# A change to a kernel

A Trainium2 kernel in raw Bass. Each change is traced through the code before it is run; then its result is given, and at the end why.

## The reference

~~~python
import numpy as np
import jax
import jax.numpy as jnp
def _softmax(x, axis=-1):
    return jax.nn.softmax(x, axis=axis)
def _gelu(x):
    return jax.nn.gelu(x, approximate=True)
def _silu(x):
    return jax.nn.silu(x)
def _sigmoid(x):
    return jax.nn.sigmoid(x)
def _layernorm(x, axis=-1, eps=1e-05):
    m = jnp.mean(x, axis=axis, keepdims=True)
    v = jnp.var(x, axis=axis, keepdims=True)
    return (x - m) / jnp.sqrt(v + eps)
def _scatter_add(tgt, idx, src, axis=0):
    return tgt.at[idx].add(src)
def _segment_sum(src, seg, n):
    return jax.ops.segment_sum(src, seg, n)
kernel_name = 'mk_rec_standalone_d1_rec_r8_078547'
def setup_inputs(seed: int=0):
    np.random.seed(seed)
    _w = jnp.asarray
    def _rec_inputs():
        import jax
        import jax.numpy as jnp
        _rk = jax.random.key(seed)
        r_inputs = -4.11716e-05 + 1 * jax.random.normal(jax.random.fold_in(_rk, 1), (2048, 64, 256), jnp.float32)
        return r_inputs
    r_inputs = _rec_inputs()
    def _L0_rec_setup():
        import jax, jax.numpy as jnp
        import numpy as np
        B, N, D = (1024, 64, 256)
        key = jax.random.key(seed)
        inputs = jax.random.normal(key, (B, N, D), dtype=jnp.float32)
        return {'inputs': inputs}
    _L0_rec_all = _L0_rec_setup()
    _L0_rec_in = {k: v for k, v in _L0_rec_all.items() if k in ()}
    del _L0_rec_all
    return {'r_inputs': r_inputs}
def reference(r_inputs):
    import jax
    import jax.numpy as jnp
    def _L0_rec_ref(inputs):
        import jax, jax.numpy as jnp
        import numpy as np
        B, N, D = (1024, 64, 256)
        Z = jnp.einsum('bnd,bmd->bnm', inputs, inputs)
        n = inputs.shape[1]
        li, lj = jnp.tril_indices(n, k=-1)
        return Z[:, li, lj]
    y = _L0_rec_ref(r_inputs)
    return y
_drawn_inputs = setup_inputs
def setup_inputs(seed=0):
    import zlib
    import numpy as np
    out = dict(_drawn_inputs(seed))
    spreads = {}
    factors = {}
    for name, (base, spread) in spreads.items():
        noise = np.random.default_rng([zlib.crc32(name.encode()), seed]).standard_normal(out[name].shape)
        drawn = base * np.exp(spread * noise) if base else spread * noise
        out[name] = jnp.asarray(drawn.astype(out[name].dtype))
    for name, factor in factors.items():
        out[name] = (out[name] * factor).astype(out[name].dtype)
    return out
~~~

## The kernel

This version passes the check below.

~~~python
from contextlib import ExitStack
import concourse.bass as bass
from concourse import mybir
F32 = mybir.dt.float32
PARTS = 128
HALF = PARTS // 2
BLOCK = 32
QUADRANTS = PARTS // BLOCK
SIDES = 2
def first_column(i):
    return i * (i - 1) // 2
def gram_lower_triangle(nc: bass.Bass, x: bass.AP, y: bass.AP):
    BATCHES, ROWS, DIM = x.shape
    PACKED = y.shape[1]
    JOINED = ROWS // BLOCK
    CHUNKS = DIM // BLOCK
    SLOTS = 2
    TILE = QUADRANTS * SIDES * SLOTS
    TILES = BATCHES // TILE
    PER_SIDE = QUADRANTS * SLOTS
    IN_RING = 8
    RING = 3
    BANKS = 4
    ARRAY_TILES = QUADRANTS * SIDES
    BEFORE_LOOP = TILES % RING
    LATE_CHUNK = CHUNKS - 2
    GROUP_TILES = 8
    GROUP = GROUP_TILES * TILE
    GROUPS = TILES // GROUP_TILES
    KEPT = GROUP // SIDES
    RUNS = KEPT // BLOCK
    PIECES = 4
    PIECE = ROWS // PIECES
    PIECE_LAG = GROUP_TILES + 2
    STORE_LAG = PIECE_LAG + 2 * PIECES + 2 + IN_RING
    x_pairs = x.rearrange("b (i r) d -> (b i) (r d)", r=JOINED)
    with ExitStack() as stack:
        def sbuf(name, shape):
            return stack.enter_context(nc.sbuf_tensor(name, shape, F32))
        def semaphore(name):
            return stack.enter_context(nc.semaphore(name))
        x_in = sbuf("x_in", [PARTS, IN_RING, SIDES * SLOTS, JOINED * DIM])
        x_turned = sbuf("x_turned", [PARTS, RING, SIDES * SLOTS, CHUNKS, ROWS])
        products = sbuf("products", [PARTS, 2, ROWS, KEPT])
        row_halves = sbuf("row_halves", [PARTS, ROWS, RUNS, BLOCK])
        packed_rows = sbuf("packed_rows", [PARTS, 2, RUNS, PACKED])
        banks = [stack.enter_context(nc.psum_tensor(f"slot_banks{s}", [PARTS, BANKS, 8, ROWS], F32))
                 for s in range(SLOTS)]
        loaded = [semaphore(f"loaded{k}") for k in range(IN_RING)]
        turned = [semaphore(f"turned{j}") for j in range(RING)]
        multiplied = [semaphore(f"slot_multiplied{s}") for s in range(SLOTS)]
        kept = [[semaphore(f"kept{j}_{s}") for s in range(SLOTS)] for j in range(RING)]
        rows_turned = semaphore("rows_turned")
        packed_home = semaphore("packed_home")
        packed_across = semaphore("packed_across")
        stored = [semaphore(f"stored{b}") for b in range(2)]
        block = stack.enter_context(nc.Block())
        turned_ahead = [RING if j >= BEFORE_LOOP else 0 for j in range(RING)]
        kept_ahead = [(turned_ahead[j], RING if j + 1 >= BEFORE_LOOP else 0) for j in range(RING)]
        def turned_value(t):
            return turned_ahead[t % RING] + (t // RING + 1) * RING
        def kept_value(t, slot):
            return kept_ahead[t % RING][slot] + (t // RING + 1) * RING
        @block.sync
        def _(sync):
            def load(t):
                k = t % IN_RING
                if t >= IN_RING:
                    sync.wait_ge(turned[(t - IN_RING) % RING], turned_value(t - IN_RING))
                sync.dma_start(x_in[:, k], x_pairs[t * TILE * BLOCK:(t + 1) * TILE * BLOCK].rearrange(
                    "(k p) e -> p k e", p=PARTS)).then_inc(loaded[k], 16)
            def store(group):
                buffer = group % 2
                sync.wait_ge(packed_home, (group + 1) * PIECES)
                sync.wait_ge(packed_across, (group + 1) * (PIECES // 2))
                for run in range(RUNS):
                    first = group * GROUP + run * BLOCK * SIDES
                    rows = y[first:first + BLOCK * SIDES].rearrange("(t s u) c -> s t u c", s=SIDES, u=PER_SIDE)
                    for side in range(SIDES):
                        sync.dma_start(rows[side], packed_rows[side * HALF:side * HALF + BLOCK, buffer, run]).then_inc(
                            stored[buffer], 16)
            for t in range(TILES):
                load(t)
                group, behind = divmod(t - STORE_LAG, GROUP_TILES)
                if group >= 0 and behind == 0:
                    store(group)
            for group in range((TILES - 1 - STORE_LAG) // GROUP_TILES + 1, GROUPS):
                store(group)
            for b in range(2):
                sync.wait_ge(stored[b], (GROUPS - b + 1) // 2 * SIDES * RUNS * 16)
        @block.gpsimd
        def _(pool):
            for j in range(RING):
                if turned_ahead[j]:
                    pool.sem_inc(turned[j], turned_ahead[j])
                for slot in range(SLOTS):
                    if kept_ahead[j][slot]:
                        pool.sem_inc(kept[j][slot], kept_ahead[j][slot])
            for group in range(GROUPS):
                buffer = group % 2
                if group >= 2:
                    pool.wait_ge(stored[buffer], group // 2 * SIDES * RUNS * 16)
                for piece in range(PIECES // 2, PIECES):
                    pool.wait_ge(rows_turned, group * PIECES + piece + 1)
                    for i in range(max(BLOCK + 1, piece * PIECE), (piece + 1) * PIECE):
                        for side in range(SIDES):
                            first = side * HALF
                            last = nc.gpsimd.tensor_copy(
                                packed_rows[first:first + BLOCK, buffer, :,
                                            first_column(i) + BLOCK:first_column(i) + i],
                                row_halves[first + BLOCK:first + HALF, i, :, 0:i - BLOCK])
                    last.then_inc(packed_across, 1)
        @block.vector
        def _(dve):
            def turn(t):
                k, j = t % IN_RING, t % RING
                dve.wait_ge(loaded[k], (t // IN_RING + 1) * 16)
                if t >= RING:
                    dve.wait_ge(multiplied[SLOTS - 1], (t - RING + 1) * ARRAY_TILES)
                nc.vector.transpose(
                    x_turned[:, j].rearrange("p k c (i r) -> p k r c i", r=JOINED),
                    x_in[:, k].rearrange("p k (r c d) -> p k r c d", r=JOINED, c=CHUNKS)).then_inc(turned[j], RING)
            def turn_rows(group, piece):
                rows = slice(piece * PIECE, (piece + 1) * PIECE)
                if piece == 0:
                    last = (group + 1) * GROUP_TILES - 1
                    dve.wait_ge(kept[last % RING][SLOTS - 1], kept_value(last, SLOTS - 1))
                if group > 0:
                    dve.wait_ge(packed_home, (group - 1) * PIECES + piece + 1)
                    if piece >= PIECES // 2:
                        dve.wait_ge(packed_across, (group - 1) * (PIECES // 2) + piece - PIECES // 2 + 1)
                nc.vector.transpose(
                    row_halves[:, rows].rearrange("p i h j -> p (i h) j"),
                    products[:, group % 2, rows, :].rearrange("p i (h q) -> p (i h) q", q=BLOCK)).then_inc(
                    rows_turned, 1)
            for t in range(TILES):
                turn(t)
                group, behind = divmod(t - PIECE_LAG, GROUP_TILES)
                if group >= 0 and behind % 2 == 0:
                    turn_rows(group, behind // 2)
            for n in range((TILES - 1 - PIECE_LAG) // 2 + 1, GROUPS * PIECES):
                turn_rows(n // PIECES, n % PIECES)
        @block.tensor
        def _(pe):
            def multiply(j, step, first_of_all=False):
                pe.wait_ge(turned[j], step)
                for slot in range(SLOTS):
                    if slot > 0 and not first_of_all:
                        pe.wait_ge(kept[(j - 1) % RING][slot], step)
                    for c in range(CHUNKS):
                        if slot == SLOTS - 1 and c == LATE_CHUNK:
                            pe.wait_ge(kept[j][0], step)
                        for g in range(QUADRANTS):
                            for side in range(SIDES):
                                rows = x_turned[g * BLOCK:(g + 1) * BLOCK, j, side * SLOTS + slot, c, :]
                                done = nc.tensor.matmul(
                                    banks[slot][side * HALF:(side + 1) * HALF, g, 0, :], rows, rows,
                                    start=c == 0, stop=c == CHUNKS - 1)
                                if c == CHUNKS - 1:
                                    done.then_inc(multiplied[slot], 1)
            for t in range(BEFORE_LOOP):
                multiply(t, RING, first_of_all=t == 0)
            laps = TILES // RING
            with pe.Fori(2 * RING, (laps + 2) * RING, RING) as step:
                for n in range(RING):
                    multiply((BEFORE_LOOP + n) % RING, step)
        @block.scalar
        def _(act):
            def keep(t, slot):
                group, in_group = divmod(t, GROUP_TILES)
                if group >= 2 and in_group == 0 and slot == 0:
                    act.wait_ge(rows_turned, (group - 1) * PIECES)
                act.wait_ge(multiplied[slot], (t + 1) * ARRAY_TILES)
                first = in_group * PER_SIDE + slot * QUADRANTS
                nc.scalar.copy(products[:, group % 2, :, first:first + QUADRANTS],
                               banks[slot][:, :, 0, :].rearrange("p g i -> p i g")).then_inc(kept[t % RING][slot], RING)
            def pack(n, quarter):
                group, piece = divmod(n, PIECES)
                buffer = group % 2
                if piece == 0 and quarter == 0 and group >= 2:
                    act.wait_ge(stored[buffer], group // 2 * SIDES * RUNS * 16)
                if quarter == 0:
                    act.wait_ge(rows_turned, n + 1)
                first = piece * PIECE + quarter * (PIECE // 4)
                for i in range(max(1, first), first + PIECE // 4):
                    at = first_column(i)
                    if i < BLOCK:
                        last = nc.scalar.copy(packed_rows[:, buffer, :, at:at + i], row_halves[:, i, :, 0:i])
                    elif i % 2 == 0:
                        two = packed_rows[:, buffer, :, at:at + 2 * i].rearrange("p h (w c) -> p h w c", w=2)
                        last = nc.scalar.copy(two[:, :, :, 0:BLOCK],
                                              row_halves[:, i:i + 2].rearrange("p w h j -> p h w j"))
                if quarter == 3:
                    last.then_inc(packed_home, 1)
            behind = 0
            for t in range(TILES):
                for slot in range(SLOTS):
                    keep(t, slot)
                    if 2 * t + slot > 2 * PIECE_LAG:
                        pack(behind // 4, behind % 4)
                        behind += 1
            for n in range(behind, GROUPS * PIECES * 4):
                pack(n // 4, n % 4)
def kernel(r_inputs):
    import numpy as np
    from concourse import bacc
    from concourse.bass_utils import run_bass_kernel_spmd
    x = np.ascontiguousarray(r_inputs)
    batches, rows, _ = x.shape
    nc = bacc.Bacc("TRN2", target_bir_lowering=False, num_devices=1)
    x_dram = nc.dram_tensor("x_dram", x.shape, F32, kind="ExternalInput").ap()
    y_dram = nc.dram_tensor("y_dram", (batches, rows * (rows - 1) // 2), F32, kind="ExternalOutput").ap()
    gram_lower_triangle(nc, x_dram, y_dram)
    result = run_bass_kernel_spmd(nc, [{"x_dram": x}], core_ids=[0])
    return result.results[0]["y_dram"]
~~~

## The check

Each version is built for the chip and then run in the instruction-level simulator with its race detector on. The run must end, and the outputs must be finite and agree with the reference within bounds. A version can fail by a data race, a semaphore race, a deadlock, NaN or inf, wrong values, a read of memory that it has not written, or a refusal by the build. The simulator fills memory that was never written with NaN and refuses most reads of bytes that still belong to an earlier tile. The race detector takes semaphore waits and drains, with what follows from them, as order. Queue order serves between TensorE's matmuls and transposes, except in the row-tile case below; on another engine it does not order a compute instruction's write after an earlier compute instruction's read, whatever the distance. It also counts as data races, when nothing orders them, two engines on one PSUM bank and 32-partition quadrant, reads included; two matmuls from different row tiles of one tiling mode into one bank and quadrant; and two Pool instructions in which different Q7 cores both read or both write the same 16 partitions, the cores being counted from each operand's start partition. A wait on an engine's compute instruction covers its earlier compute instructions. Most reads of SBUF or PSUM bytes last written under another tensor's name are refused, padding included.

## Change 1, to the kernel above

~~~diff
--- before.py
+++ after.py
@@ -15,24 +15,31 @@
     JOINED = ROWS // BLOCK
     CHUNKS = DIM // BLOCK
     SLOTS = 2
-    TILE = QUADRANTS * SIDES * SLOTS
+    PER_SIDE = QUADRANTS * SLOTS
+    TILE = SIDES * PER_SIDE
     TILES = BATCHES // TILE
-    PER_SIDE = QUADRANTS * SLOTS
     IN_RING = 8
-    RING = 3
+    ARRAY_TILES = QUADRANTS * SIDES
+    LAP = 3
+    LAPS = -(-TILES // LAP)
+    BLANK = LAPS * LAP - TILES
+    SETS = 2
+    SET_SLOTS = LAP * SLOTS // SETS
     BANKS = 4
-    ARRAY_TILES = QUADRANTS * SIDES
-    BEFORE_LOOP = TILES % RING
-    LATE_CHUNK = CHUNKS - 2
     GROUP_TILES = 8
+    GROUP_SLOTS = GROUP_TILES * SLOTS
     GROUP = GROUP_TILES * TILE
     GROUPS = TILES // GROUP_TILES
     KEPT = GROUP // SIDES
     RUNS = KEPT // BLOCK
+    KEPT_RING = 3
     PIECES = 4
+    LONG_PIECES = PIECES // 2
     PIECE = ROWS // PIECES
-    PIECE_LAG = GROUP_TILES + 2
-    STORE_LAG = PIECE_LAG + 2 * PIECES + 2 + IN_RING
+    PIECE_LAG = GROUP_TILES + 3
+    PACK_LAG = 2 * PIECE_LAG + 1
+    STORE_LAG = PIECE_LAG + 2 * PIECES + 3 + IN_RING
+    STORES = SIDES * 16
     x_pairs = x.rearrange("b (i r) d -> (b i) (r d)", r=JOINED)
     with ExitStack() as stack:
         def sbuf(name, shape):
@@ -40,167 +47,208 @@
         def semaphore(name):
             return stack.enter_context(nc.semaphore(name))
         x_in = sbuf("x_in", [PARTS, IN_RING, SIDES * SLOTS, JOINED * DIM])
-        x_turned = sbuf("x_turned", [PARTS, RING, SIDES * SLOTS, CHUNKS, ROWS])
-        products = sbuf("products", [PARTS, 2, ROWS, KEPT])
+        x_turned = sbuf("x_turned", [PARTS, LAP, SIDES * SLOTS, CHUNKS, ROWS])
+        products = sbuf("products", [PARTS, KEPT_RING, ROWS, KEPT])
         row_halves = sbuf("row_halves", [PARTS, ROWS, RUNS, BLOCK])
         packed_rows = sbuf("packed_rows", [PARTS, 2, RUNS, PACKED])
-        banks = [stack.enter_context(nc.psum_tensor(f"slot_banks{s}", [PARTS, BANKS, 8, ROWS], F32))
-                 for s in range(SLOTS)]
+        bank_sets = [stack.enter_context(nc.psum_tensor(f"bank_set{s}", [PARTS, BANKS, 8, ROWS], F32))
+                     for s in range(SETS)]
         loaded = [semaphore(f"loaded{k}") for k in range(IN_RING)]
-        turned = [semaphore(f"turned{j}") for j in range(RING)]
-        multiplied = [semaphore(f"slot_multiplied{s}") for s in range(SLOTS)]
-        kept = [[semaphore(f"kept{j}_{s}") for s in range(SLOTS)] for j in range(RING)]
+        turned = [semaphore(f"turned{j}") for j in range(LAP)]
+        kept = [semaphore(f"set_kept{s}") for s in range(SETS)]
+        tile_multiplied = [semaphore(f"tile_multiplied{j}") for j in range(LAP)]
+        half_multiplied = semaphore("half_multiplied")
         rows_turned = semaphore("rows_turned")
         packed_home = semaphore("packed_home")
         packed_across = semaphore("packed_across")
+        last_carried = semaphore("last_carried")
+        last_packed = semaphore("last_packed")
         stored = [semaphore(f"stored{b}") for b in range(2)]
         block = stack.enter_context(nc.Block())
-        turned_ahead = [RING if j >= BEFORE_LOOP else 0 for j in range(RING)]
-        kept_ahead = [(turned_ahead[j], RING if j + 1 >= BEFORE_LOOP else 0) for j in range(RING)]
-        def turned_value(t):
-            return turned_ahead[t % RING] + (t // RING + 1) * RING
-        def kept_value(t, slot):
-            return kept_ahead[t % RING][slot] + (t // RING + 1) * RING
+        def place(t):
+            return divmod(t + BLANK, LAP)
+        def piece_rows(piece):
+            return slice(ROWS - (piece + 1) * PIECE, ROWS - piece * PIECE)
+        def wait_packed_free(engine, group):
+            if group >= 2:
+                engine.wait_ge(stored[group % 2], group // 2 * STORES)
+        def pack_short(copy, group, i):
+            at = first_column(i)
+            return copy(packed_rows[:, group % 2, :, at:at + i], row_halves[:, i, :, 0:i])
+        def pack_long_pair(copy, group, i):
+            at = first_column(i)
+            two = packed_rows[:, group % 2, :, at:at + 2 * i].rearrange("p h (w c) -> p h w c", w=2)
+            return copy(two[:, :, :, 0:BLOCK], row_halves[:, i:i + 2].rearrange("p w h j -> p h w j"))
+        def carry_across(copy, group, i, side):
+            first, at = side * HALF, first_column(i)
+            return copy(packed_rows[first:first + BLOCK, group % 2, :, at + BLOCK:at + i],
+                        row_halves[first + BLOCK:first + HALF, i, :, 0:i - BLOCK])
         @block.sync
         def _(sync):
             def load(t):
                 k = t % IN_RING
                 if t >= IN_RING:
-                    sync.wait_ge(turned[(t - IN_RING) % RING], turned_value(t - IN_RING))
-                sync.dma_start(x_in[:, k], x_pairs[t * TILE * BLOCK:(t + 1) * TILE * BLOCK].rearrange(
-                    "(k p) e -> p k e", p=PARTS)).then_inc(loaded[k], 16)
-            def store(group):
-                buffer = group % 2
+                    lap, j = place(t - IN_RING)
+                    sync.wait_ge(turned[j], (lap + 1) * LAP)
+                elif t >= 2:
+                    sync.wait_ge(loaded[t - 1], 16)
+                group, in_group = divmod(t, GROUP_TILES)
+                for side in range(SIDES):
+                    first = (group * GROUP + side * KEPT + in_group * PER_SIDE) * BLOCK
+                    sync.dma_start(x_in[:, k, side * SLOTS:(side + 1) * SLOTS],
+                                   x_pairs[first:first + PER_SIDE * BLOCK].rearrange("(k p) e -> p k e", p=PARTS)
+                                   ).then_inc(loaded[k], 16)
+            def store(group, columns):
+                for side in range(SIDES):
+                    first = group * GROUP + side * KEPT
+                    sync.dma_start(y[first:first + KEPT, columns].rearrange("(h q) c -> q h c", q=BLOCK),
+                                   packed_rows[side * HALF:side * HALF + BLOCK, group % 2, :, columns]).then_inc(
+                        stored[group % 2], 16)
+            def store_whole(group):
                 sync.wait_ge(packed_home, (group + 1) * PIECES)
-                sync.wait_ge(packed_across, (group + 1) * (PIECES // 2))
-                for run in range(RUNS):
-                    first = group * GROUP + run * BLOCK * SIDES
-                    rows = y[first:first + BLOCK * SIDES].rearrange("(t s u) c -> s t u c", s=SIDES, u=PER_SIDE)
-                    for side in range(SIDES):
-                        sync.dma_start(rows[side], packed_rows[side * HALF:side * HALF + BLOCK, buffer, run]).then_inc(
-                            stored[buffer], 16)
+                sync.wait_ge(packed_across, (group + 1) * LONG_PIECES)
+                store(group, slice(0, PACKED))
             for t in range(TILES):
                 load(t)
                 group, behind = divmod(t - STORE_LAG, GROUP_TILES)
                 if group >= 0 and behind == 0:
-                    store(group)
-            for group in range((TILES - 1 - STORE_LAG) // GROUP_TILES + 1, GROUPS):
-                store(group)
+                    store_whole(group)
+            for group in range((TILES - 1 - STORE_LAG) // GROUP_TILES + 1, GROUPS - 1):
+                store_whole(group)
+            group, long_rows = GROUPS - 1, first_column(BLOCK)
+            sync.wait_ge(packed_home, group * PIECES + LONG_PIECES)
+            sync.wait_ge(packed_across, (group + 1) * LONG_PIECES)
+            sync.wait_ge(last_carried, 1)
+            store(group, slice(long_rows, PACKED))
+            sync.wait_ge(packed_home, GROUPS * PIECES - 1)
+            sync.wait_ge(last_packed, 1)
+            store(group, slice(0, long_rows))
             for b in range(2):
-                sync.wait_ge(stored[b], (GROUPS - b + 1) // 2 * SIDES * RUNS * 16)
+                groups = (GROUPS - b + 1) // 2
+                sync.wait_ge(stored[b], (groups + (1 if group % 2 == b else 0)) * STORES)
         @block.gpsimd
         def _(pool):
-            for j in range(RING):
-                if turned_ahead[j]:
-                    pool.sem_inc(turned[j], turned_ahead[j])
-                for slot in range(SLOTS):
-                    if kept_ahead[j][slot]:
-                        pool.sem_inc(kept[j][slot], kept_ahead[j][slot])
+            pool.sem_inc(kept[1], LAP)
             for group in range(GROUPS):
-                buffer = group % 2
-                if group >= 2:
-                    pool.wait_ge(stored[buffer], group // 2 * SIDES * RUNS * 16)
-                for piece in range(PIECES // 2, PIECES):
+                last_group = group == GROUPS - 1
+                wait_packed_free(pool, group)
+                for piece in range(LONG_PIECES):
                     pool.wait_ge(rows_turned, group * PIECES + piece + 1)
-                    for i in range(max(BLOCK + 1, piece * PIECE), (piece + 1) * PIECE):
-                        for side in range(SIDES):
-                            first = side * HALF
-                            last = nc.gpsimd.tensor_copy(
-                                packed_rows[first:first + BLOCK, buffer, :,
-                                            first_column(i) + BLOCK:first_column(i) + i],
-                                row_halves[first + BLOCK:first + HALF, i, :, 0:i - BLOCK])
+                    rows = piece_rows(piece)
+                    for i in range(max(BLOCK + 1, rows.start), rows.stop):
+                        for side in range(1 if last_group else SIDES):
+                            last = carry_across(nc.gpsimd.tensor_copy, group, i, side)
                     last.then_inc(packed_across, 1)
+            pool.wait_ge(rows_turned, GROUPS * PIECES)
+            rows = piece_rows(PIECES - 1)
+            for i in range(1, rows.stop):
+                last = pack_short(nc.gpsimd.tensor_copy, GROUPS - 1, i)
+            last.then_inc(last_packed, 1)
         @block.vector
         def _(dve):
             def turn(t):
-                k, j = t % IN_RING, t % RING
-                dve.wait_ge(loaded[k], (t // IN_RING + 1) * 16)
-                if t >= RING:
-                    dve.wait_ge(multiplied[SLOTS - 1], (t - RING + 1) * ARRAY_TILES)
+                k, (lap, j) = t % IN_RING, place(t)
+                dve.wait_ge(loaded[k], (t // IN_RING + 1) * (SIDES * 16))
+                if lap > 0:
+                    dve.wait_ge(tile_multiplied[j], lap * ARRAY_TILES)
                 nc.vector.transpose(
                     x_turned[:, j].rearrange("p k c (i r) -> p k r c i", r=JOINED),
-                    x_in[:, k].rearrange("p k (r c d) -> p k r c d", r=JOINED, c=CHUNKS)).then_inc(turned[j], RING)
-            def turn_rows(group, piece):
-                rows = slice(piece * PIECE, (piece + 1) * PIECE)
+                    x_in[:, k].rearrange("p k (r c d) -> p k r c d", r=JOINED, c=CHUNKS)).then_inc(turned[j], LAP)
+            def turn_rows(n):
+                group, piece = divmod(n, PIECES)
+                rows = piece_rows(piece)
                 if piece == 0:
-                    last = (group + 1) * GROUP_TILES - 1
-                    dve.wait_ge(kept[last % RING][SLOTS - 1], kept_value(last, SLOTS - 1))
+                    lap, s = divmod(((group + 1) * GROUP_SLOTS - 1 + BLANK * SLOTS) // SET_SLOTS, SETS)
+                    dve.wait_ge(kept[s], (lap + 1 + s) * LAP)
                 if group > 0:
-                    dve.wait_ge(packed_home, (group - 1) * PIECES + piece + 1)
-                    if piece >= PIECES // 2:
-                        dve.wait_ge(packed_across, (group - 1) * (PIECES // 2) + piece - PIECES // 2 + 1)
+                    dve.wait_ge(packed_home, n - PIECES + 1)
+                    if piece < LONG_PIECES:
+                        dve.wait_ge(packed_across, (group - 1) * LONG_PIECES + piece + 1)
                 nc.vector.transpose(
                     row_halves[:, rows].rearrange("p i h j -> p (i h) j"),
-                    products[:, group % 2, rows, :].rearrange("p i (h q) -> p (i h) q", q=BLOCK)).then_inc(
+                    products[:, group % KEPT_RING, rows, :].rearrange("p i (h q) -> p (i h) q", q=BLOCK)).then_inc(
                     rows_turned, 1)
+            for j in range(BLANK):
+                nc.vector.memset(x_turned[:, j], 0.0).then_inc(turned[j], LAP)
+            turned_rows = 0
             for t in range(TILES):
                 turn(t)
-                group, behind = divmod(t - PIECE_LAG, GROUP_TILES)
-                if group >= 0 and behind % 2 == 0:
-                    turn_rows(group, behind // 2)
-            for n in range((TILES - 1 - PIECE_LAG) // 2 + 1, GROUPS * PIECES):
-                turn_rows(n // PIECES, n % PIECES)
+                if t >= PIECE_LAG and (t - PIECE_LAG) % 2 == 0:
+                    turn_rows(turned_rows)
+                    turned_rows += 1
+            for n in range(turned_rows, GROUPS * PIECES):
+                turn_rows(n)
+            wait_packed_free(dve, GROUPS - 1)
+            dve.wait_ge(rows_turned, (GROUPS - 1) * PIECES + LONG_PIECES)
+            for i in range(BLOCK + 1, ROWS):
+                last = carry_across(nc.vector.tensor_copy, GROUPS - 1, i, 1)
+            last.then_inc(last_carried, 1)
         @block.tensor
         def _(pe):
-            def multiply(j, step, first_of_all=False):
+            def multiply(j, step):
                 pe.wait_ge(turned[j], step)
                 for slot in range(SLOTS):
-                    if slot > 0 and not first_of_all:
-                        pe.wait_ge(kept[(j - 1) % RING][slot], step)
+                    s, at = divmod(j * SLOTS + slot, SET_SLOTS)
+                    if s == 1 and at == 0:
+                        pe.wait_ge(kept[1], step)
                     for c in range(CHUNKS):
-                        if slot == SLOTS - 1 and c == LATE_CHUNK:
-                            pe.wait_ge(kept[j][0], step)
+                        if j == LAP - 1 and slot == SLOTS - 1 and c == CHUNKS - 2:
+                            pe.wait_ge(kept[0], step)
                         for g in range(QUADRANTS):
                             for side in range(SIDES):
                                 rows = x_turned[g * BLOCK:(g + 1) * BLOCK, j, side * SLOTS + slot, c, :]
                                 done = nc.tensor.matmul(
-                                    banks[slot][side * HALF:(side + 1) * HALF, g, 0, :], rows, rows,
+                                    bank_sets[s][side * HALF:(side + 1) * HALF, g, at, :], rows, rows,
                                     start=c == 0, stop=c == CHUNKS - 1)
                                 if c == CHUNKS - 1:
-                                    done.then_inc(multiplied[slot], 1)
-            for t in range(BEFORE_LOOP):
-                multiply(t, RING, first_of_all=t == 0)
-            laps = TILES // RING
-            with pe.Fori(2 * RING, (laps + 2) * RING, RING) as step:
-                for n in range(RING):
-                    multiply((BEFORE_LOOP + n) % RING, step)
+                                    if slot == SLOTS - 1:
+                                        done.then_inc(tile_multiplied[j], 1)
+                                    elif at == SET_SLOTS - 1:
+                                        done.then_inc(half_multiplied, 1)
+            with pe.Fori(LAP, (LAPS + 1) * LAP, LAP) as step:
+                for j in range(LAP):
+                    multiply(j, step)
         @block.scalar
         def _(act):
-            def keep(t, slot):
-                group, in_group = divmod(t, GROUP_TILES)
-                if group >= 2 and in_group == 0 and slot == 0:
-                    act.wait_ge(rows_turned, (group - 1) * PIECES)
-                act.wait_ge(multiplied[slot], (t + 1) * ARRAY_TILES)
-                first = in_group * PER_SIDE + slot * QUADRANTS
-                nc.scalar.copy(products[:, group % 2, :, first:first + QUADRANTS],
-                               banks[slot][:, :, 0, :].rearrange("p g i -> p i g")).then_inc(kept[t % RING][slot], RING)
-            def pack(n, quarter):
-                group, piece = divmod(n, PIECES)
-                buffer = group % 2
-                if piece == 0 and quarter == 0 and group >= 2:
-                    act.wait_ge(stored[buffer], group // 2 * SIDES * RUNS * 16)
+            def keep(lap, s):
+                act.wait_ge(half_multiplied if s == 0 else tile_multiplied[LAP - 1], (lap + 1) * ARRAY_TILES)
+                begin = (lap * SETS + s) * SET_SLOTS - BLANK * SLOTS
+                slot, end = max(0, begin), begin + SET_SLOTS
+                while slot < end:
+                    group, in_group = divmod(slot, GROUP_SLOTS)
+                    count = min(end - slot, GROUP_SLOTS - in_group)
+                    if group >= KEPT_RING and in_group == 0:
+                        act.wait_ge(rows_turned, (group - KEPT_RING + 1) * PIECES)
+                    last = nc.scalar.copy(
+                        products[:, group % KEPT_RING, :, in_group * QUADRANTS:(in_group + count) * QUADRANTS].rearrange(
+                            "p i (m g) -> p i m g", g=QUADRANTS),
+                        bank_sets[s][:, :, slot - begin:slot - begin + count, :].rearrange("p g m i -> p i m g"))
+                    slot += count
+                last.then_inc(kept[s], LAP)
+            def pack(n):
+                group, quarter = divmod(n, PIECES * 4)
+                piece, quarter = divmod(quarter, 4)
+                if piece == 0 and quarter == 0:
+                    wait_packed_free(act, group)
                 if quarter == 0:
-                    act.wait_ge(rows_turned, n + 1)
-                first = piece * PIECE + quarter * (PIECE // 4)
+                    act.wait_ge(rows_turned, group * PIECES + piece + 1)
+                first = piece_rows(piece).start + quarter * (PIECE // 4)
                 for i in range(max(1, first), first + PIECE // 4):
-                    at = first_column(i)
                     if i < BLOCK:
-                        last = nc.scalar.copy(packed_rows[:, buffer, :, at:at + i], row_halves[:, i, :, 0:i])
+                        last = pack_short(nc.scalar.copy, group, i)
                     elif i % 2 == 0:
-                        two = packed_rows[:, buffer, :, at:at + 2 * i].rearrange("p h (w c) -> p h w c", w=2)
-                        last = nc.scalar.copy(two[:, :, :, 0:BLOCK],
-                                              row_halves[:, i:i + 2].rearrange("p w h j -> p h w j"))
+                        last = pack_long_pair(nc.scalar.copy, group, i)
                 if quarter == 3:
                     last.then_inc(packed_home, 1)
-            behind = 0
-            for t in range(TILES):
-                for slot in range(SLOTS):
-                    keep(t, slot)
-                    if 2 * t + slot > 2 * PIECE_LAG:
-                        pack(behind // 4, behind % 4)
-                        behind += 1
-            for n in range(behind, GROUPS * PIECES * 4):
-                pack(n // 4, n % 4)
+            n = 0
+            for lap in range(LAPS):
+                for s in range(SETS):
+                    keep(lap, s)
+                    while n + PACK_LAG < (lap * SETS + s + 1) * SET_SLOTS - BLANK * SLOTS:
+                        pack(n)
+                        n += 1
+            for n in range(n, (GROUPS * PIECES - 1) * 4):
+                pack(n)
 def kernel(r_inputs):
     import numpy as np
     from concourse import bacc
~~~

### Trace

1. The hunks in order.
   - Constants: LAP 3, LAPS 43, BLANK 1, SETS 2, SET_SLOTS 3, KEPT_RING 3, PIECE_LAG 11, PACK_LAG 23, STORE_LAG 30, STORES 32.
   - Buffers: `products` gains a third group buffer. PSUM becomes `bank_set0/1`, using columns `at` 0..2.
   - Semaphores: new `tile_multiplied`, `half_multiplied`, `last_carried` and `last_packed`; `kept` is now per set.
   - Helpers: `place`, reversed `piece_rows`, and pack and carry functions.
   - Sync: each load becomes two DMAs, with a throttle on `loaded[t - 1]`; two DMAs per store; the last group is stored in two column parts.
   - Pool: one seed; carries for long rows; short packing of the last piece.
   - Vector: a memset of the blank tile, new waits, a final carry of side 1.
   - Tensor: a full loop over laps.
   - Scalar: copies of three slots, packing with a lag.

2. Space. x_in 65536 + x_turned 24576 + products 49152 + row_halves 16384 + packed_rows 32256 = 187904 bytes per partition. The Trainium skill (SBUF) gives about 208 KiB usable, which is 212992 bytes. PSUM takes 2 × 8 KiB = 16 KiB. Both fit.

3. Is the blank tile sound? `place(0)` = (0,1) and `place(2)` = (1,0). `nc.vector.memset(x_turned[:, j], 0.0).then_inc(turned[j], LAP)` brings turned[0] to 3, and the first lap waits for 3. turn(2) waits `tile_multiplied[0]` >= 8, the eight increments of the blank tile's slot 1. The bytes are written before the read, and the overwrite is ordered.

4. PSUM sets. j0s0, j0s1 and j1s0 give set 0, at 0, 1, 2; j1s1, j2s0 and j2s1 give set 1. `half_multiplied` rises by 8 per lap at j1s0; tile_multiplied[2] rises by 8 at j2s1. Each slot's eight chunks finish before the next slot's start flag, so clearing the bank's bits loses no open sum. Row tile g writes bank g only, and the sides use different quadrants. Set 0 is written again only after `pe.wait_ge(kept[0], step)` in j=2, and set 1 after `kept[1]`. Scalar reads one set while TensorE writes the other.

5. Can the seed on kept[1] be confused with Scalar's increments? keep(0,1) waits for tile_multiplied[2] >= 8, which lies behind PE's wait kept[1] >= 3, which only Pool's seed can meet. The order is fixed. Vector waits (lap+2)*3 for set 1, matching seed plus copies.

6. keep. Lap 0, set 0: begin -2, slot 0, end 1, so it reads at=2 only. A middle trip, set index 16: slots 46..48 split into 2 + 1 at group 3, with a wait rows_turned >= 4 before the second copy. Last: slots 253..255. The increment on the last copy covers the earlier one. The source is partitions plus three free dims (i, m, g), in fp32; Scalar may read PSUM.

7. Batch mapping. Load row = group*128 + side*64 + tile*8 + slot*4 + g; the products column is tile*8 + slot*4 + g = h*32 + q; the store uses "(h q) c -> q h c" from group*128 + side*64. They agree. In the long pair, row i+1 begins at at+i, which is w=1. Pieces are 48..63, 32..47, 16..31, 0..15, so the long pieces are 0 and 1. Values agree.

8. Is there a deadlock? turn_rows(n), at tile 11+2n, needs packed_home n-3, hence pack(4n-13), hence more than 4n+10 slots kept; tiles up to 2n+6 or 2n+7 suffice and are already turned. pack(4n) comes after more than 4n+23 slots are kept and needs turn_rows(n), which Vector issues after turn(2n+11). Group 2's packing needs store 0, issued at t=30; that needs load(30), which waits only for tile 22. The tail stores need 60+2, 32, 1, then 63, 1; Scalar issues 252 quarters, which gives 63. No cycle.

9. Store totals. Buffer 1: 7 × 32 + 4 × 16 = 288 = (8+1) × 32. Buffer 0: 8 × 32 = 256. Waits by Pool, Scalar and Vector use full totals, and a later store on the same buffer is issued only after those engines have passed their waits. This closes.

10. `loaded`. Tile t issues two DMAs, each `.then_inc(loaded[k], 16)`, so a load is worth 32, and Vector waits for (t//8+1)*32, a full total. Sync has, for t=2..7, `sync.wait_ge(loaded[t - 1], 16)`. At t=2 both DMAs of tile 1 are issued with nothing between them. Which increment meets 16? The Trainium skill (DMA) says completion is not FIFO per issuing engine, and that with two DMAs in flight on one semaphore the later one's engine completions can fill the earlier one's count. Side 0 alone, side 1 alone, or a mix meets 16. No data is read on the strength of this wait, since Vector still waits for 32, so values are unharmed. The wait can still be met by different increments, unordered among themselves. It is present on every schedule from t=2.

11. Load reuse. For t >= 8, `turned[j]` >= (lap+1)*3 orders the overwrite of x_in after Vector's read and after its wait for 32. This closes.

12. Vector's last carry: one SBUF input, partitions 96..127 to 64..95, waiting rows_turned >= 62 (its own transposes) and stored[1] >= 224. Scalar writes columns at..at+32 and this copy writes from at+32 on, so they are disjoint. `last_carried` guards the store.

13. Pool's tail. Group 15's side 0 carries read partitions 32..63 from an operand starting at 32, so core 0 reads 32..47. `pack_short(nc.gpsimd.tensor_copy, GROUPS - 1, i)` starts at 0 over 128 partitions, so core 2 reads 32..47. Does `pool.wait_ge(rows_turned, GROUPS * PIECES)` order them? turn_rows(63) stands behind packed_across >= 30, which is group 14 only. Nothing returns group 15's carries to Pool. Different cores read the same 16 partitions with no order between them. The check's wording counts that as a data race, though the bytes (rows above 32 against rows below 16) are disjoint. The writes of 0..31 use the same cores.

14. Weighing. Space, PSUM order, mapping, counts and progress all close. Two places stay open: the half-count wait of step 10, met at the third load on every schedule, and the Pool pair of step 13, met only in the last group. The first is met first and fits a semaphore race. Some doubt remains over whether the detector treats two DMAs of one queue on one semaphore as ordered; if it does, the Pool pair is next. The forecast is a semaphore race on `loaded[1]`.

Verdict before the run: it fails with a semaphore race (chance of passing: 32 in 100).

### Result

The version failed with a semaphore race.

~~~text
SemaphoreRace: SP (I-57) waits for semaphore $101 loaded1 >= 16, which can be met by SP (I-54) (incremented it to 16) and also by SP (I-55) (incremented it to 32): on hardware the wait may pass after either.
~~~

## Trying a fix

Step 10 names it: the throttle waits for `loaded[t - 1]` >= 16, while tile 1's DMAs, I-54 and I-55, take `loaded1` to 16 and 32. The wait needs the full `SIDES * 16`. Step 13's unordered Pool reads need their own wait on `packed_across`, added here.

~~~diff
--- before.py
+++ after.py
@@ -92,5 +92,5 @@
                     sync.wait_ge(turned[j], (lap + 1) * LAP)
                 elif t >= 2:
-                    sync.wait_ge(loaded[t - 1], 16)
+                    sync.wait_ge(loaded[t - 1], SIDES * 16)
                 group, in_group = divmod(t, GROUP_TILES)
                 for side in range(SIDES):
@@ -141,4 +141,5 @@
                     last.then_inc(packed_across, 1)
             pool.wait_ge(rows_turned, GROUPS * PIECES)
+            pool.wait_ge(packed_across, GROUPS * LONG_PIECES)
             rows = piece_rows(PIECES - 1)
             for i in range(1, rows.stop):
~~~

Both DMAs of tile t-1 must now land to give 32, and the next load on that semaphore is issued later, so no other increment can meet the wait. Pool's 32 increments of `packed_across` all precede its new wait, so it cannot deadlock, and it orders group 15's carries before the short copies. Buffers and totals stay unchanged. The remaining risk is a fault in the last group's split stores or the set counts that the early stop hid. Chance of passing: 85 in 100.

The patched version passed the check.

The pass confirms the patch's two lines together; neither was run alone, so the `packed_across` wait rests on the check's rule for two Pool instructions and not on a run of its own, and the patched version was not run on a chip. The `SIDES * 16` threshold cures the ambiguity and keeps the change whole. It gives up some overlap: for t from 2 to 7, a load is no longer issued while either DMA of the tile before is still in flight.

## Why change 1 failed

The deciding rule is the check's: a wait that unordered increments can meet in different ways is a semaphore race, even where no data rests on it. The Trainium skill's DMA page gives the ground, since completion is not FIFO per issuing engine. Before the change each load was one DMA, and `load` had no wait on `loaded`. By the code a chip would not be harmed: an early pass changes timing only (not run).

The trace in hindsight. The forecast before the run was right, and step 10 decided it. The failing run settles the doubt of step 14: the detector does not treat the increments of two DMAs of one queue on one semaphore as ordered when the two are issued with nothing between them. The space sum (187904), the store totals (288 and 256) and the 252 quarters hold on a recount. That run did not reach the Pool pair of step 13, and the patched version orders it with `pool.wait_ge(packed_across, GROUPS * LONG_PIECES)` before the short packing. No run shows whether the check would have reported that pair. No step rested on left-out lines.

To carry over. When one DMA is split into two on the same semaphore, recheck every wait on it, throttles included: a threshold equal to one DMA's increment can be met by either, unless the second DMA's increment is ordered after the wait or after the first DMA's increment. Where neither order holds, wait for the full sum or add such an order.
